# A change to a kernel

A Trainium2 kernel in raw Bass. Each change is traced through the code before it is run; then its result is given, and at the end why.

## The inputs

The reference program's inputs, by name, type and shape:

~~~text
x: float32 [16, 128, 256]
fside_S2_0: float32 [128]
ctx_2048: float32 [16, 128, 256]
g_xattn: float32 [2]
g_ffn: float32 [2]
L0_xattn_k: float32 [16, 256]
L0_ffn_Wr: float32 [256, 8]
L0_ffn_Wg: float32 [8, 256, 176]
L0_ffn_Wu: float32 [8, 256, 176]
L0_ffn_Wd: float32 [8, 176, 256]
L0_ffn_Sg: float32 [256, 704]
L0_ffn_Su: float32 [256, 704]
L0_ffn_Sd: float32 [704, 256]
L0_ffn_Wsg: float32 [256, 1]
L1_ffn_gate_w: float32 [8, 256]
L1_ffn_w_up: float32 [704, 256]
L1_ffn_w_gate: float32 [704, 256]
L1_ffn_w_down: float32 [256, 704]
L1_ffn_up_A: float32 [8, 16, 256]
L1_ffn_up_B: float32 [8, 704, 16]
L1_ffn_gate_A: float32 [8, 16, 256]
L1_ffn_gate_B: float32 [8, 704, 16]
L1_ffn_down_A: float32 [8, 16, 704]
L1_ffn_down_B: float32 [8, 256, 16]
~~~

## The kernel

This version passes the check below. Parts that the changes do not touch are left out, as marked.

~~~python
from contextlib import ExitStack
import concourse.bass as bass
from concourse import mybir
F32 = mybir.dt.float32
F32R = mybir.dt.float32r
BF16 = mybir.dt.bfloat16
I32 = mybir.dt.int32
ALU = mybir.AluOpType
ACT = mybir.ActivationFunctionType
AX_X = mybir.AxisListType.X
P = 128
B = 16
D = 256
DT = D // P
G = 4
BG = B // G
NT = BG * P
NH0, I0 = 16, 8
HALF = I0 // 2
# ... lines 20 to 25 left out
J0 = EJ + SJ
# ... lines 27 to 32 left out
NR = E + 2
HEADS, HD = 16, 16
HH = P // HD
VA = HD + 1
EPS = 1e-5
MASKED = -10000.0
# ... lines 39 to 44 stand in the diff
    def __init__(self, sem):
        self.sem, self.base, self.n = sem, 0, 0
    def mark(self, ins):
        ins.then_inc(self.sem, 1)
        self.n += 1
    def value(self):
        return self.base + self.n
    def enter(self, g, per, start):
        self.base, self.n = g * per + start, 0
# ... lines 54 to 60 stand in the diff
        sem = lambda name: es.enter_context(nc.semaphore(name))
        bank = [es.enter_context(nc.psum_tensor(f"bank{i}", [P, 1024], F32)) for i in range(4)]
        X = sb("X", [P, B, D])
        ident = sb("ident", [P, P])
        identb = sb("identb", [P, P], BF16)
        ones_blk = sb("ones_blk", [P, NH0, I0])
        neg = sb("neg", [P, 4, P], BF16)
        bias_c = sb("bias_c", [P, 1])
        gate_in = sb("gate_in", [P, 4])
        gate = sb("gate", [P, 4])
        ramp = sb("ramp", [P, E])
        wr_sb = sb("wr_sb", [P, DT, NR])
        gw_sb = sb("gw_sb", [P, DT, E])
# ... lines 74 to 87 left out
                at += n
            return views
        (toep, ctxN, ctxT, vN, vT, kv_, zr_, z4, stg_) = carve(
            A1, [NH0 * 2 * P, BG * D, BG * D, BG * D, BG * D, 1024, 1024, 8 * HALF * P, 2 * W0T])
# ... lines 92 to 98 stand in the diff
        z4 = z4.rearrange("p (q i t) -> p q i t", q=8, i=HALF)
        stg = stg_.rearrange("p (u n) -> p u n", u=2)
        yb = [bank[0][:, 0:512], bank[0][:, 512:1024]]
        TV, WB, OB = bank[1], bank[2], bank[3]
# ... lines 103 to 106 left out
        xH = R1[:, r_at:r_at + DT * NT].rearrange("p (k t) -> p k t", k=DT)
        xL = R1[:, r_at + 2 * NT:r_at + 4 * NT].rearrange("p (k t) -> p k t", k=DT)
        hH = R1[:, r_at + 4 * NT:r_at + 6 * NT].rearrange("p (u t) -> p u t", u=2)
        hL = R1[:, r_at + 6 * NT:r_at + 8 * NT].rearrange("p (u t) -> p u t", u=2)
        xn, xT = (A1[:, at:at + BG * D] for at in (NH0 * 2 * P, NH0 * 2 * P + 2 * BG * D))
        xn = xn.rearrange("p (b d) -> p b d", b=BG)
        spread = A1[:, NH0 * 2 * P:NH0 * 2 * P + 2 * NT].rearrange("p (r b t) -> p r b t", r=2, b=BG)
        xT = xT.rearrange("p (k t) -> p k t", k=DT)
# ... lines 115 to 124 left out
        qT = A1[:, 4096:5120].rearrange("p (b k t) -> p b k t", b=BG, k=DT)
        qn = A1[:, 5120:6144].rearrange("p (b d) -> p b d", b=BG)
        kbd_ = A1[:, 7168:15360]
        kbd = kbd_.rearrange("p (r b k h t) -> p r b k h t", r=2, b=2, k=DT, h=HH)
# ... lines 129 to 135 left out
        (dsilu_, dxT_, dcb_, dM2_, dscaled_, dc1_, dc2_, dw_) = carve(
            A1, [2 * NT, G * DT * NT, G * 2 * NT, G * NT, 2 * NT, 2 * NT, 2 * NT, 3 * NT])
        dxT = dxT_.rearrange("p (g k t) -> p g k t", g=G, k=DT)
# ... lines 139 to 144 left out
        dhot = d_tmp.bitcast(BF16).rearrange("p (r b t) -> p r b t", r=2, b=B)
        dsilu, dscaled, dc1, dc2 = (v.rearrange("p (u t) -> p u t", u=2) for v in (dsilu_, dscaled_, dc1_, dc2_))
        (dst_, dmv_, dvar, dtmp, drs, dnb, dlg_, deq_, dl2_, do1_, do2_, drk, dtop, dctok, cT_) = carve(
            A1[:, 31 * NT:], [B * 6, B * 2, B, B, B, B, B * E, B * E, B * E, B * E, B * E, B, 2 * B, 2 * B, P])
        dstat = dst_.rearrange("p (b s) -> p b s", b=B)
        dmv = dmv_.rearrange("p (b s) -> p b s", b=B)
        dlg, deq, dl2, do1, do2 = (v.rearrange("p (b e) -> p b e", b=B) for v in (dlg_, deq_, dl2_, do1_, do2_))
        cT = cT_[0:2 * B, :]
# ... lines 153 to 161 left out
        mneg, mtop, msum, mrcp = (small[0:2 * B, 300 + i:301 + i] for i in range(4))
# ... lines 163 to 167 left out
            EV += [(j, 0), (j - 1, 1)]
        EV.append((SJ - 1, 1))
        NE = len(EV)
        Z_ORDER = (0, 2, 1, 3)
# ... lines 172 to 179 stand in the diff
        dve_step = sem("dve_step")
        ve_ready, sd_ready, ln_ready, vN_ready = sem("ve_ready"), sem("sd_ready"), sem("ln_ready"), sem("vN_ready")
        vtp_ready, vT_ready, bvx_ready, w_ready, t_done = (
            sem("vtp_ready"), sem("vT_ready"), sem("bvx_ready"), sem("w_ready"), sem("t_done"))
        kv_ready, y_ready, z_ready, z4_ready, o_ready, a_done = (
            sem("kv_ready"), sem("y_ready"), sem("z_ready"), sem("z4_ready"), sem("o_ready"), sem("a_done"))
        xturned, xT_ready, xH_ready, xL_ready = sem("xturned"), sem("xT_ready"), sem("xH_ready"), sem("xL_ready")
        logits_ready, expin_ready, exp_ready, spread_ready, spread_turned, comb_ready = (
            sem("logits_ready"), sem("expin_ready"), sem("exp_ready"), sem("spread_ready"), sem("spread_turned"),
            sem("comb_ready"))
        gu_ready, silu_ready, scaled_ready, h_ready, hH_ready, hL_ready, down_done, b_done = (
            sem("gu_ready"), sem("silu_ready"), sem("scaled_ready"), sem("h_ready"), sem("hH_ready"), sem("hL_ready"),
            sem("down_done"), sem("b_done"))
        kbd_zeroed, qT_turned, qT_ready = sem("kbd_zeroed"), sem("qT_turned"), sem("qT_ready")
        kbd_loaded = [sem("kbd_loaded0"), sem("kbd_loaded1")]
        va_loaded = [sem("va_loaded0"), sem("va_loaded1")]
        stg1_loaded = [sem("stg1_loaded0"), sem("stg1_loaded1")]
        w1H_ready, w1L_ready = sem("w1H_ready"), sem("w1L_ready")
        scores_ready, shifted, exp_done, p_turned, pT_ready, pv_done, o_read, c_done = (
            sem("scores_ready"), sem("shifted"), sem("exp_done"), sem("p_turned"), sem("pT_ready"), sem("pv_done"),
            sem("o_read"), sem("c_done"))
        d_logits, tops_ready, tops_turned, topmax_ready, cexp_ready, c_ready, c_back, ctok_ready = (
            sem("d_logits"), sem("tops_ready"), sem("tops_turned"), sem("topmax_ready"), sem("cexp_ready"),
            sem("c_ready"), sem("c_back"), sem("ctok_ready"))
        hot_ready = [sem("hot_ready0"), sem("hot_ready1")]
        dM_turned, dM_ready, dMD_ready = sem("dM_turned"), sem("dM_ready"), sem("dMD_ready")
        dcb_turned, dcb_ready = sem("dcb_turned"), sem("dcb_ready")
        z_psum, zm_ready, zH_ready, zL_ready = sem("z_psum"), sem("zm_ready"), sem("zH_ready"), sem("zL_ready")
        ev_ready, dsilu_ready, dscaled_ready, ch_ready, sum_ready = (
            sem("ev_ready"), sem("dsilu_ready"), sem("dscaled_ready"), sem("ch_ready"), sem("sum_ready"))
        cH_ready, cL_ready, sH_ready, sL_ready, ddown_done = (
            sem("cH_ready"), sem("cL_ready"), sem("sH_ready"), sem("sL_ready"), sem("ddown_done"))
        w_mixed, w_sum, wsH_ready, wsL_ready, dn_ready, d_done = (
# ... lines 213 to 229 stand in the diff
                u = c[1] % 2
                n = c[0] * CH + c[1]
                if not first:
                    sp.wait_ge(wL_ready, n - 1)
                sp.dma_start(stg[:, u, :], w0[n]).then_inc(stg_loaded[u], 16)
# ... lines 235 to 249 stand in the diff
            sp.wait_ge(a_done, 1 + 2 * G)
            if PHASES == 2:
                sp.wait_ge(b_done, 1 + 2 * G)
            def keys(g, r):
                src = ctx_t[bass.ds(g, 1)].rearrange("a p (k b) t -> (a p) b k t", k=DT)
                for h in range(HH):
                    for b in range(2):
                        sp.dma_start(kbd[h * HD:(h + 1) * HD, r, b, :, h, :],
                                     src[h * HD:(h + 1) * HD, 2 * r + b, :, :]).then_inc(kbd_loaded[r], 16)
            def values(g, r):
                sp.dma_start(va[:, r], ctx_one[bass.ds(g * BG + 2 * r, 2)].rearrange("b p h e -> p b h e")
                             ).then_inc(va_loaded[r], 16)
            def weights1(g, r):
                if not isinstance(g, int) or g > 0:
                    sp.wait_ge(w1L_ready, 2 * g + r - 1)
                sp.dma_start(stg1[r], w1[bass.ds(2 * g + r, 1)].rearrange("a p n -> (a p) n")
                             ).then_inc(stg1_loaded[r], 16)
            if PHASES > 2:
                sp.wait_ge(kbd_zeroed, J0 - 1)
# ... lines 269 to 271 left out
                sp.wait_ge(b_done, 1 + 2 * G)
                for r in range(2):
                    weights1(0, r)
                with sp.Fori(0, G - 1) as g:
                    for r in range(2):
                        sp.wait_ge(scores_ready, 8 * g + 4 * r + 4)
                        keys(g + 1, r)
                        weights1(g + 1, r)
                        sp.wait_ge(pv_done, 1 + 8 * g + 4 * r + 4)
                        values(g + 1, r)
                sp.wait_ge(c_done, B)
            if PHASES > 3:
                with sp.Fori(0, G) as g:
                    sp.wait_ge(d_done, 1 + 2 * (g + 1))
                    sp.dma_start(out[bass.ds(g * BG, BG)].rearrange("b p d -> p b d"), X[:, bass.ds(g * BG, BG), :]
                                 ).then_inc(out_stored, 16)
                sp.wait_ge(out_stored, 16 * G)
            else:
                sp.dma_start(out.rearrange("b p d -> p b d"), X[:]).then_inc(out_stored, 16)
# ... lines 291 to 297 stand in the diff
            c.mark(nc.gpsimd.memset(ident[:], 0.0))
            c.mark(nc.gpsimd.memset(ones_blk[:], 1.0))
            c.mark(nc.gpsimd.memset(neg[:], 0.0))
# ... lines 301 to 303 left out
            c.mark(nc.gpsimd.affine_select(out=ones_blk[:], in_=ones_blk[:], compare_op=ALU.is_ge, fill=0.0, base=0,
                                           pattern=[[-I0, NH0], [0, I0]], channel_multiplier=1))
# ... lines 306 to 308 left out
            c.mark(nc.gpsimd.affine_select(out=ones_blk[:], in_=ones_blk[:], compare_op=ALU.is_ge, fill=0.0,
                                           base=I0 - 1, pattern=[[I0, NH0], [0, I0]], channel_multiplier=-1))
            c.mark(nc.gpsimd.tensor_copy(identb[:], ident[:]))
            def split_low(g, c):
                n = g * CH + c
# ... lines 314 to 323 stand in the diff
                for j in range(J0 - 1):
                    nc.gpsimd.memset(kbd_[:, j * 512:(j + 1) * 512], 0.0).then_inc(kbd_zeroed, 1)
            def split_low1(g, r):
                n = 2 * g + r
                pool.wait_ge(w1H_ready, n + 1)
                dst = bass.ds(n * W1C, W1C)
                nc.gpsimd.tensor_tensor(w1L[:, dst], stg1[r], w1H[:, dst].bitcast(F32), ALU.subtract
                                        ).then_inc(w1L_ready, 1)
            if PHASES > 2:
# ... lines 333 to 335 left out
            if PHASES > 3:
                def d_difference(g):
                    nc.gpsimd.tensor_tensor(dMD, dM2[:, bass.ds(g, 1)], dM1[:, bass.ds(g, 1)].bitcast(F32),
                                            ALU.subtract).then_inc(dMD_ready, 1)
                pool.wait_ge(dM_ready, 2 * G)
                d_difference(0)
                with pool.Fori(0, G - 1) as g:
                    pool.wait_ge(zm_ready, 4 * (g + 1))
# ... lines 344 to 350 stand in the diff
                for b in range(BG):
                    nc.scalar.activation(dst[:, b:b + 1, :], X[:, bass.ds(g * BG + b, 1), :], ACT.Identity,
                                         bias=nb[:, b:b + 1], scale=rs[:, b:b + 1]).then_inc(vN_ready, 1)
            def a_prep(g, first=False):
                if not first:
                    act.wait_ge(w_ready, g)
                normed(g, vN)
            def a_turned(g, first=False):
                act.wait_ge(vtp_ready, g + 1)
                if not first:
                    act.wait_ge(kv_ready, NH0 * g)
                for k in range(DT):
                    nc.scalar.activation(vT[:, k * BG:(k + 1) * BG, :], TV[:, k * NT:(k + 1) * NT], ACT.Copy
                                         ).then_inc(vT_ready, 1)
            def split_high(g, c):
                n = g * CH + c
                act.wait_ge(stg_loaded[c % 2], (g * (CH // 2) + c // 2 + 1) * 16)
                nc.scalar.activation(w0H[:, bass.ds(n, 1), :], stg[:, c % 2:c % 2 + 1, :], ACT.Copy).then_inc(wH_ready, 1)
# ... lines 369 to 376 stand in the diff
                if b == 0:
                    act.wait_ge(ln_ready, G * phase + g + 1)
                nc.scalar.activation(dst[:, b:b + 1, :], X[:, bass.ds(g * BG + b, 1), :], ACT.Identity,
                                     bias=nb[:, b:b + 1], scale=rs[:, b:b + 1]).then_inc(vN_ready, 1)
            def b_norm(g, b):
                if b == 0:
                    if isinstance(g, int) and g == 0:
                        act.wait_ge(t_done, G)
# ... lines 385 to 387 left out
            def b_turned(g):
# ... lines 389 to 391 left out
                nc.scalar.activation(xT, TP[:].rearrange("p (k t) -> p k t", k=DT), ACT.Copy).then_inc(xT_ready, 1)
# ... lines 393 to 395 left out
            def b_high_x(g):
                act.wait_ge(xT_ready, g + 1)
                for k in range(DT):
# ... lines 399 to 402 left out
            def b_silu_of(g, j, first=False):
                pr = TAIL if j == J0 - 1 else P
                act.wait_ge(gu_ready, J0 * g + j + 1)
                if not first:
                    act.wait_ge(h_ready, 1 + J0 * g + j - 1)
                nc.scalar.activation(b_silu[0:pr, j % 2], G_[j % 2][0:pr], ACT.Silu).then_inc(silu_ready, 1)
            def b_high(g, j):
                pr = TAIL if j == J0 - 1 else P
                act.wait_ge(h_ready, 1 + J0 * g + j + 1)
                if j >= 2:
                    act.wait_ge(down_done, 1 + J0 * g + j - 1)
                else:
                    act.wait_ge(down_done, 1 + J0 * g)
# ... lines 416 to 447 left out
            if PHASES > 1:
                act.wait_ge(a_done, 1 + 2 * G)
# ... lines 450 to 455 left out
            def c_high(g, r):
                n = 2 * g + r
                act.wait_ge(stg1_loaded[r], 16 * (g + 1))
                nc.scalar.activation(w1H[:, bass.ds(n * W1C, W1C)], stg1[r], ACT.Copy).then_inc(w1H_ready, 1)
# ... lines 460 to 472 left out
            def c_take_q(g, b):
                act.wait_ge(qT_turned, BG * g + b + 1)
                act.wait_ge(scores_ready, 8 * (g - 1) + 2 * b + 2)
                nc.scalar.activation(qT[:, b], TQ.rearrange("p (k t) -> p k t", k=DT), ACT.Copy).then_inc(qT_ready, 1)
# ... lines 477 to 489 left out
            if PHASES > 2:
                act.wait_ge(qT_turned, BG)
                act.wait_ge(b_done, 1 + 2 * G)
# ... lines 493 to 526 left out
            def d_high_x(g):
                for k in range(DT):
                    nc.scalar.activation(xH[:, k], dxT[:, bass.ds(g, 1), k], ACT.Copy).then_inc(xH_ready, 1)
# ... lines 530 to 571 left out
            if PHASES > 3:
                act.wait_ge(c_done, B)
# ... lines 574 to 579 left out
        def _(dve):
# ... lines 581 to 584 left out
            def stats_parts(g, gain):
                def moments():
                    for b in range(BG):
                        step.mark(nc.vector.bn_stats(st[:, b, :], X[:, bass.ds(g * BG + b, 1), :]))
                return [moments] + shift_parts(st, mv, ve[:], sd[:], rs[:], nb[:], gain)
            def shift_parts(st, mv, ve, tmp, rs, nb, gain):
                def guess():
# ... lines 592 to 596 left out
                    link(nc.vector.tensor_scalar(ve, mv[:, :, 1], EPS, None, ALU.add))
                    link(nc.vector.tensor_scalar(rs.bitcast(I32), ve.bitcast(I32), 1, None, ALU.logical_shift_right))
                    link(nc.vector.tensor_scalar(rs.bitcast(I32), rs.bitcast(I32), -1, RSQRT_GUESS, ALU.mult, ALU.add))
                def newton(last=False):
                    link(nc.vector.tensor_tensor(tmp, rs, rs, ALU.mult))
                    link(nc.vector.tensor_tensor(tmp, tmp, ve, ALU.mult))
                    link(nc.vector.tensor_scalar(tmp, tmp, -0.5, 1.5, ALU.mult, ALU.add))
                    if last and gain is not None:
                        link(nc.vector.scalar_tensor_tensor(out=rs, in0=rs, scalar=gain, in1=tmp,
                                                            op0=ALU.mult, op1=ALU.mult))
                    else:
                        link(nc.vector.tensor_tensor(rs, rs, tmp, ALU.mult))
                def shift():
                    newton(True)
                    nc.vector.scalar_tensor_tensor(out=nb, in0=mv[:, :, 0], scalar=-1.0, in1=rs,
                                                   op0=ALU.mult, op1=ALU.mult).then_inc(ln_ready, 1)
                return [guess, newton, newton, shift]
            def stats(g, gain):
                for part in stats_parts(g, gain):
                    part()
            def scale_shift(*args):
# ... lines 618 to 647 stand in the diff
                nc.vector.scalar_tensor_tensor(out=vN, in0=vN, scalar=bias_c[:, 0:1], in1=ctxN,
                                               op0=ALU.mult, op1=ALU.mult).then_inc(bvx_ready, 1)
            def a_skip(g):
                dve.wait_ge(w_ready, g + 1)
                Xg = X[:, bass.ds(g * BG, BG), :]
                link(nc.vector.tensor_tensor(vN, WB[:].rearrange("p (b d) -> p b d", b=BG), ctxN, ALU.mult))
                nc.vector.tensor_tensor(Xg, Xg, vN, ALU.add).then_inc(t_done, 1)
            def a_finish(g):
                for k in range(2):
                    dve.wait_ge(o_ready, 1 + 2 * g + 1 + k)
                    if k == 0:
                        dve.wait_ge(t_done, g + 1)
# ... lines 660 to 687 stand in the diff
                    wide = lambda v: v.unsqueeze(2).to_broadcast([P, n, E])
                    order = ramp[:].unsqueeze(1).to_broadcast([P, n, E])
                    if found is None:
                        link(nc.vector.tensor_reduce(mx, src, AX_X, ALU.max))
# ... lines 692 to 695 left out
                    link(nc.vector.tensor_tensor(eq, eq, order, ALU.mult))
                    link(nc.vector.tensor_reduce(rk, eq, AX_X, ALU.max))
                    link(nc.vector.tensor_tensor(dst, order, wide(rk), ALU.is_equal))
                def second():
                    link(nc.vector.scalar_tensor_tensor(out=l2, in0=dst1, scalar=FAR, in1=lg,
                                                        op0=ALU.mult, op1=ALU.add))
                    first_max(l2, m2, dst2, found)
                return [lambda: first_max(lg, m1, dst1), second]
            def route_parts(g):
                tops = top2(lg[:, :, 0:E], eq, rk[:, :, 0], l2, m1, m2, oh1, oh2)
                def first():
                    dve.wait_ge(logits_ready, g + 1)
                    link(nc.vector.tensor_copy(lg, TP[:, 0:BG * NR].rearrange("p (b e) -> p b e", b=BG)))
                    tops[0]()
                    step.mark(nc.vector.tensor_tensor(es_[:, :, 0:E], lg[:, :, 0:E],
                                                      m1.unsqueeze(2).to_broadcast([P, BG, E]), ALU.subtract))
                    nc.vector.tensor_scalar(es_[:, :, E], lg[:, :, E], -1.0, None, ALU.mult).then_inc(expin_ready, 1)
                def second():
                    tops[1]()
                    link(nc.vector.tensor_tensor(oh1, oh1, oh2, ALU.add))
                def weigh():
                    dve.wait_ge(exp_ready, g + 1)
                    step.mark(nc.vector.tensor_reduce(den[:, 0:BG], es_[:, :, 0:E], AX_X, ALU.add))
                    link(nc.vector.tensor_scalar(den[:, BG:], es_[:, :, E], 1.0, None, ALU.add))
                    link(nc.vector.reciprocal(rcp, den))
                    link(nc.vector.tensor_tensor(oh1, oh1, es_[:, :, 0:E], ALU.mult))
                    link(nc.vector.tensor_tensor(oh1, oh1, rcp[:, 0:BG].unsqueeze(2).to_broadcast([P, BG, E]), ALU.mult))
                def spread_out():
                    step.mark(nc.vector.tensor_copy(spread[:, 0].rearrange("p b (e r) -> p b e r", e=E),
                                                    oh1.unsqueeze(3).to_broadcast([P, BG, E, RANK])))
                    nc.vector.tensor_copy(spread[:, 1], rcp[:, BG:].unsqueeze(2).to_broadcast([P, BG, P])
                                          ).then_inc(spread_ready, 1)
                return [first, second, weigh, spread_out]
            N_ROUTE = 1 + 11 + 1 + 1 + 1 + 1 + 1 + 1 + 1 + 1
            def b_low_x(g):
                for k in range(DT):
# ... lines 732 to 734 left out
            def b_hidden(g, j):
# ... lines 736 to 739 left out
                nc.vector.tensor_tensor(b_scaled[0:pr, j % 2], U_[j % 2][0:pr], b_comb[0:pr, 0 if j < EJ else 1],
                                        ALU.mult).then_inc(scaled_ready, 1)
                dve.wait_ge(silu_ready, J0 * g + j + 1)
                dve.wait_ge(scaled_ready, J0 * g + j + 1)
                nc.vector.tensor_tensor(b_h[0:pr, j % 2], b_silu[0:pr, j % 2], b_scaled[0:pr, j % 2], ALU.mult
                                        ).then_inc(h_ready, 1)
# ... lines 746 to 750 left out
            def b_tiles(g, more):
                if more:
                    beside = dict(zip((1, 2, 3, 4, 5, 12, 13, 14, 15), stats_parts(g + 1, None) + route_parts(g + 1)))
                elif PHASES > 2:
                    beside = dict(zip((5, 6, 7, 8, 9), stats_parts(0, HD ** -0.5)))
                else:
                    beside = {}
# ... lines 758 to 767 left out
            def b_finish(g):
                dve.wait_ge(down_done, 1 + J0 * (g + 1))
                for k in range(2):
                    Xg = X[:, bass.ds(g * BG + 2 * k, 2), :]
                    nc.vector.scalar_tensor_tensor(
                        out=Xg, in0=DN[:, k * 512:(k + 1) * 512].rearrange("p (b d) -> p b d", b=2),
                        scalar=gate[:, 2:3], in1=Xg, op0=ALU.mult, op1=ALU.add).then_inc(b_done, 1)
# ... lines 775 to 786 left out
            def c_finish(g, b):
# ... lines 788 to 791 left out
                nc.vector.scalar_tensor_tensor(out=otmp, in0=O[:, :, 0:HD], scalar=gate[:, 1:2],
                                               in1=r16.unsqueeze(2).to_broadcast([P, HEADS, HD]),
                                               op0=ALU.mult, op1=ALU.mult).then_inc(o_read, 1)
# ... lines 795 to 809 left out
            def d_choose():
# ... lines 811 to 825 left out
                for r, hot in enumerate((do1, do2)):
# ... lines 827 to 830 left out
                    if r == 0:
                        dve.wait_ge(tops_turned, 1)
                        link(nc.vector.tensor_reduce(mtop, bank[2][0:2 * B, 512:512 + P], AX_X, ALU.max))
                        nc.vector.tensor_scalar(mneg, mtop, -1.0, None, ALU.mult).then_inc(topmax_ready, 1)
# ... lines 835 to 837 left out
                nc.vector.tensor_copy(dctok, bank[2][:, 512 + P:512 + P + 2 * B]).then_inc(ctok_ready, 1)
# ... lines 839 to 850 left out
            def d_split_z(g):
                dve.wait_ge(dMD_ready, g + 1)
                for n, r in enumerate(Z_ORDER):
                    dve.wait_ge(z_psum, 2 * g + n % 2 + 1)
                    m = (dM1[:, bass.ds(g, 1)] if r % 2 == 0 else dMD).bitcast(F32)
                    nc.vector.tensor_tensor(dz[r], (U_, G_)[r // 2][0], m, ALU.mult).then_inc(zm_ready, 1)
# ... lines 857 to 885 left out
            def d_mix(g):
                dve.wait_ge(ddown_done, 1 + SJ * (g + 1))
                nc.vector.tensor_tensor(dw[:, 1], bank[2][:, 512:1024], dM1[:, bass.ds(g, 1)].bitcast(F32), ALU.mult
# ... lines 889 to 893 left out
                nc.vector.tensor_tensor(dw[:, 0], dw[:, 0], dM2[:, bass.ds(g, 1)], ALU.mult).then_inc(w_mixed, 1)
                dve.wait_ge(w_mixed, 1 + 4 * g + 4)
                nc.vector.tensor_tensor(dw[:, 2], dw[:, 0], dw[:, 1], ALU.add).then_inc(w_sum, 1)
                dve.wait_ge(wsH_ready, g + 1)
                nc.vector.tensor_tensor(dwL, dw[:, 2], dwH.bitcast(F32), ALU.subtract).then_inc(wsL_ready, 1)
            def d_finish(g):
                dve.wait_ge(dn_ready, 1 + g + 1)
                for k in range(2):
                    Xg = X[:, bass.ds(g * BG + 2 * k, 2), :]
                    nc.vector.scalar_tensor_tensor(
                        out=Xg, in0=DN[:, k * 512:(k + 1) * 512].rearrange("p (b d) -> p b d", b=2),
                        scalar=gate[:, 3:4], in1=Xg, op0=ALU.mult, op1=ALU.add).then_inc(d_done, 1)
# ... lines 906 to 923 left out
                if more:
                    d_first(g + 1)
                d_finish(g)
# ... lines 927 to 941 stand in the diff
            a_finish(G - 1)
            if PHASES > 1:
                b_low_x(0)
# ... lines 945 to 954 left out
            if PHASES > 2:
# ... lines 956 to 964 left out
            if PHASES > 3:
                dve.wait_ge(c_done, B)
# ... lines 967 to 969 left out
                with dve.Fori(0, G - 1) as g:
                    d_tiles(g, True)
                d_tiles(G - 1, False)
# ... lines 973 to 989 stand in the diff
                                          start=True, stop=True)
# ... lines 991 to 996 stand in the diff
                else:
                    pe.wait_ge(z_ready, 1 + NH0 * g)
                y = yb[u]
                n = BG * I0 * I0
                diag, off = toep[:, h, 0:P], toep[:, h, P:2 * P]
                kv0 = kv[:, u, 0:BG].rearrange("p q i j -> p (q i j)")
                kv1 = kv[:, u, BG:2 * BG].rearrange("p q i j -> p (q i j)")
                nc.tensor.matmul(y[:, 0:n], diag, kv0, start=True, stop=False, skip_group_check=True)
                nc.tensor.matmul(y[:, n:2 * n], diag, kv1, start=False, stop=False, skip_group_check=True)
# ... lines 1006 to 1012 stand in the diff
                        for i in range(HALF):
                            mm = nc.tensor.matmul(OB[:, b * D + k * P:b * D + (k + 1) * P], z4[:, k * BG + b, i, :],
                                                  ident[:], start=(i == 0), stop=(i == HALF - 1),
# ... lines 1016 to 1030 stand in the diff
                if isinstance(g, int) and g == 0:
                    pe.wait_ge(t_done, G)
                else:
                    pe.wait_ge(comb_ready, g)
                for k in range(DT):
# ... lines 1036 to 1039 left out
            def b_logits(g):
                pe.wait_ge(xT_ready, g + 1)
                for b in range(BG):
                    for k in range(DT):
                        mm = nc.tensor.matmul(TP[:, b * NR:(b + 1) * NR], xT[:, k, b * P:(b + 1) * P], wr_sb[:, k],
                                              start=(k == 0), stop=(k == DT - 1), skip_group_check=True)
                mm.then_inc(logits_ready, 1)
            def b_spread(g):
                pe.wait_ge(spread_ready, g + 1)
                for r in range(2):
                    for b in range(BG):
                        mm = nc.tensor.transpose(TP[:, (r * BG + b) * P:(r * BG + b + 1) * P], spread[:, r, b],
                                                 ident[:])
                mm.then_inc(spread_turned, 1)
            def b_gate_up(g, j):
# ... lines 1055 to 1059 left out
                else:
                    pe.wait_ge(h_ready, 1 + J0 * g)
                for at, dst in ((0, G_[j % 2]), (2 * P, U_[j % 2])):
# ... lines 1063 to 1065 left out
                    for wX, mX in ((w0H, xH), (w0L, xH), (w0H, xL)):
                        for k in range(DT):
# ... lines 1068 to 1071 left out
            def b_down(g, j):
                pr = TAIL if j == J0 - 1 else P
                if j == 0:
                    pe.wait_ge(b_done, 1 + 2 * g)
# ... lines 1076 to 1083 left out
                mm.then_inc(down_done, 1)
# ... lines 1085 to 1196 left out
            def d_choose():
# ... lines 1198 to 1203 left out
                nc.tensor.transpose(bank[2][0:2 * B, 512:512 + P], dtop, ident[:]).then_inc(tops_turned, 1)
# ... lines 1205 to 1220 left out
            def d_base(g, j):
# ... lines 1222 to 1228 left out
                for at, dst, zr_ in ((0, U_[j % 2], 0), (2 * P, G_[j % 2], 2)):
                    if j >= 2 and zr_ == 2:
                        pe.wait_ge(dscaled_ready, NE * g + at_ev[j - 2, 1] + 1)
                    a = [(tuple(w[:, 0:pr] for w in w1_tile(j, at + k * P, P)), (xH[:, k], xL[:, k]))
                         for k in range(DT)]
# ... lines 1234 to 1246 left out
            def d_down(g, j):
# ... lines 1248 to 1255 left out
                ends = dict(start=(j == 0), stop=(j == SJ - 1), skip=True)
# ... lines 1257 to 1270 left out
            def d_tiles(g, more):
# ... lines 1272 to 1279 left out
                    pe.wait_ge(dscaled_ready, NE * g + at_ev[SJ - 2, 1] + 1)
                    d_adapters_in(g + 1)
                d_down(g, SJ - 2)
                d_down(g, SJ - 1)
# ... lines 1284 to 1299 stand in the diff
                with pe.Fori(0, G - 1) as g:
                    b_tiles(g, True)
                b_tiles(G - 1, False)
            if PHASES > 2:
                pe.wait_ge(b_done, 1 + 2 * G)
# ... lines 1305 to 1310 left out
            if PHASES > 3:
                pe.wait_ge(c_done, B)
# ... lines 1313 to 1320 left out
def kernel(**inputs):
# ... lines 1322 to 1325 left out
    def halves(w):
        return w.reshape(DT, P, -1).transpose(1, 0, 2)
# ... lines 1328 to 1331 left out
    def expert_cols(w):
        w = w.transpose(1, 0, 2).reshape(D, P, EJ).transpose(0, 2, 1)
        return halves(w.reshape(D, -1)).reshape(P, DT, EJ, P)
    def plain_cols(w):
        return halves(padded(w, SJ * P, 1)).reshape(P, DT, SJ, P)
    def rows(w):
        return padded(w, SJ * P, 0).reshape(SJ, P, -1).transpose(1, 0, 2)
    gate0 = np.concatenate([expert_cols(a["L0_ffn_Wg"]), plain_cols(a["L0_ffn_Sg"])], 2)
    up0 = np.concatenate([expert_cols(a["L0_ffn_Wu"]), plain_cols(a["L0_ffn_Su"])], 2)
    down0 = np.concatenate([a["L0_ffn_Wd"].reshape(P, EJ, D), rows(a["L0_ffn_Sd"])], 1)
    tiles = lambda w: w.transpose(2, 0, 1, 3).reshape(w.shape[2], P, -1)
    w0 = np.concatenate([tiles(gate0), tiles(up0), down0.transpose(1, 0, 2)], 2)
    wr = halves(padded(np.concatenate([a["L0_ffn_Wr"], a["L0_ffn_Wsg"]], 1), NR, 1)).reshape(P, -1)
    er_rows = lambda w: w.reshape(P, -1)
    up1, gate1 = plain_cols(a["L1_ffn_w_up"].T), plain_cols(a["L1_ffn_w_gate"].T)
    b_up = padded(er_rows(a["L1_ffn_up_B"].transpose(0, 2, 1)), SJ * P, 1).reshape(P, SJ, P).transpose(1, 0, 2)
    b_gate = padded(er_rows(a["L1_ffn_gate_B"].transpose(0, 2, 1)), SJ * P, 1).reshape(P, SJ, P).transpose(1, 0, 2)
# ... lines 1349 to 1351 left out
    ab = np.concatenate([halves(er_rows(a["L1_ffn_up_A"]).T).reshape(P, -1),
                         halves(er_rows(a["L1_ffn_gate_A"]).T).reshape(P, -1),
                         er_rows(a["L1_ffn_down_B"].transpose(0, 2, 1))], 1)
    w1 = np.concatenate([ab, w1_tiles.transpose(1, 0, 2).reshape(P, -1)], 1).reshape(P, W1K, W1C).transpose(1, 0, 2)
    ctx_one = np.concatenate([a["ctx_2048"].reshape(B, P, HEADS, HD), np.ones((B, P, HEADS, 1), np.float32)], 3)
    gw = halves(a["L1_ffn_gate_w"].T).reshape(P, -1)
# ... lines 1358 to 1365 stand in the diff
    arrays = {k: np.ascontiguousarray(v) for k, v in arrays.items()}
    nc = bacc.Bacc("TRN2", target_bir_lowering=False, num_devices=1)
    args = [nc.dram_tensor("in_" + k, v.shape, mybir.dt.from_np(v.dtype), kind="ExternalInput").ap() for k, v in arrays.items()]
    out = nc.dram_tensor("out", (B, P, D), F32, kind="ExternalOutput").ap()
    flamingo_kernel(nc, *args, out)
    r = run_bass_kernel_spmd(nc, [{"in_" + k: v for k, v in arrays.items()}], core_ids=[0])
    return r.results[0]["out"]
~~~

## The check

Each version is built for the chip and then run in the instruction-level simulator with its race detector on. The run must end, and the outputs must be finite and agree with the reference within bounds. A version can fail by a data race, a semaphore race, a deadlock, NaN or inf, wrong values, a read of memory that it has not written, or a refusal by the build. The simulator fills memory that was never written with NaN and refuses most reads of bytes that still belong to an earlier tile. The race detector takes semaphore waits and drains, with what follows from them, as order. Queue order serves between TensorE's matmuls and transposes, except in the row-tile case below; on another engine it does not order a compute instruction's write after an earlier compute instruction's read, whatever the distance. It also counts as data races, when nothing orders them, two engines on one PSUM bank and 32-partition quadrant, reads included; two matmuls from different row tiles of one tiling mode into one bank and quadrant; and two Pool instructions in which different Q7 cores both read or both write the same 16 partitions, the cores being counted from each operand's start partition. A wait on an engine's compute instruction covers its earlier compute instructions. Most reads of SBUF or PSUM bytes last written under another tensor's name are refused, padding included.

## Change 1, to the kernel above

~~~diff
--- before.py
+++ after.py
@@ -39,6 +39,7 @@
 FAR = -1e30
 LORA_ALPHA = 2.0
 RSQRT_GUESS = 0x5F3759DF
+TOEP_H = 4
 TURN_AT = (2, 4, 6, 7)
 PHASES = 4
 class Count:
@@ -54,7 +55,7 @@
     def leave(self, per, rounds, start):
         assert self.n == per, (self.n, per)
         self.base, self.n = start + per * rounds, 0
-def flamingo_kernel(nc, x, ctx_nat, ctx_t, ctx_one, filt, bias, gates, w0, wr, w1, gw, ramp_in, out):
+def flamingo_kernel(nc, x, ctx_nat, ctx_half, ctx_t, ctx_one, filt, bias, gates, w0, wr, w1, gw, ramp_in, out):
     es = ExitStack()
     with es:
         sb = lambda name, shape, dt=F32: es.enter_context(nc.sbuf_tensor(name, shape, dt))
@@ -92,7 +93,7 @@
         toep = toep.rearrange("p (h c) -> p h c", h=NH0)
         ctxN = ctxN.rearrange("p (b d) -> p b d", b=BG)
         vN = vN.rearrange("p (b d) -> p b d", b=BG)
-        ctxT = ctxT.rearrange("p (q t) -> p q t", t=P)
+        ctxT = ctxT.rearrange("p (s q t) -> p s q t", s=2, q=8)
         vT = vT.rearrange("p (q t) -> p q t", t=P)
         kv = kv_.rearrange("p (u q i j) -> p u q i j", u=2, q=8, i=I0)
         zr = zr_.rearrange("p (u q i j) -> p u q i j", u=2, q=8, i=I0)
@@ -172,8 +173,9 @@
         at_ev = {ev: i for i, ev in enumerate(EV)}
         consts_ready = sem("consts_ready")
         x0_loaded, xrest_loaded = sem("x0_loaded"), sem("xrest_loaded")
-        small_loaded, toep_loaded = sem("small_loaded"), sem("toep_loaded")
-        ctxN_loaded, ctxT_loaded = sem("ctxN_loaded"), sem("ctxT_loaded")
+        gates_loaded, small_loaded, toep_loaded = sem("gates_loaded"), sem("small_loaded"), sem("toep_loaded")
+        ctxN_loaded = sem("ctxN_loaded")
+        ctxT_loaded = [sem("ctxT_loaded0"), sem("ctxT_loaded1")]
         stg_loaded = [sem("stg_loaded0"), sem("stg_loaded1")]
         wH_ready, wL_ready = sem("wH_ready"), sem("wL_ready")
         gate_ready = sem("gate_ready")
@@ -213,17 +215,21 @@
             sem("w_mixed"), sem("w_sum"), sem("wsH_ready"), sem("wsL_ready"), sem("dn_ready"), sem("d_done"))
         out_stored = sem("out_stored")
         block = es.enter_context(nc.Block())
-        CH = 4
+        SPLIT_AT = (2, 6, 10, 14)
+        CH = len(SPLIT_AT)
         @block.sync
         def _(sp):
             sp.dma_start(X[:, 0:BG, :], x[0:BG].rearrange("b p d -> p b d")).then_inc(x0_loaded, 16)
+            sp.dma_start(gate_in[:], gates.partition_broadcast(P)).then_inc(gates_loaded, 16)
+            sp.dma_start(bias_c[:], bias.rearrange("(p a) -> p a", a=1)).then_inc(gates_loaded, 16)
+            for s in range(2):
+                sp.dma_start(ctxT[:, s], ctx_half[0, s]).then_inc(ctxT_loaded[s], 16)
+            sp.dma_start(toep[:, 0:TOEP_H], filt[:, 0:TOEP_H]).then_inc(toep_loaded, 16)
             sp.dma_start(ctxN, ctx_nat[0:BG].rearrange("b p d -> p b d")).then_inc(ctxN_loaded, 16)
-            sp.dma_start(ctxT, ctx_t[0].rearrange("p q t -> p q t")).then_inc(ctxT_loaded, 16)
-            sp.dma_start(bias_c[:], bias.rearrange("(p a) -> p a", a=1)).then_inc(small_loaded, 16)
-            sp.dma_start(gate_in[:], gates.partition_broadcast(P)).then_inc(small_loaded, 16)
+            for h in range(TOEP_H, NH0, TOEP_H):
+                sp.dma_start(toep[:, h:h + TOEP_H], filt[:, h:h + TOEP_H]).then_inc(toep_loaded, 16)
+            sp.dma_start(X[:, BG:B, :], x[BG:B].rearrange("b p d -> p b d")).then_inc(xrest_loaded, 16)
             sp.dma_start(ramp[:], ramp_in.partition_broadcast(P)).then_inc(small_loaded, 16)
-            sp.dma_start(toep, filt).then_inc(toep_loaded, 16)
-            sp.dma_start(X[:, BG:B, :], x[BG:B].rearrange("b p d -> p b d")).then_inc(xrest_loaded, 16)
             sp.dma_start(wr_sb[:], wr.rearrange("p (k n) -> p k n", k=DT)).then_inc(small_loaded, 16)
             sp.dma_start(gw_sb[:], gw.rearrange("p (k n) -> p k n", k=DT)).then_inc(small_loaded, 16)
             def weights(c, first=False):
@@ -235,15 +241,17 @@
             weights((0, 0), True)
             weights((0, 1), True)
             def loads(g, n_chunks, more):
-                for c in range(n_chunks):
-                    weights((g, c + 2))
                 if more:
                     sp.wait_ge(t_done, g + 1)
                     sp.dma_start(ctxN, ctx_nat[bass.ds((g + 1) * BG, BG)].rearrange("b p d -> p b d")
                                  ).then_inc(ctxN_loaded, 16)
-                    sp.wait_ge(z_ready, 1 + NH0 * (g + 1))
-                    sp.dma_start(ctxT, ctx_t[bass.ds(g + 1, 1)].rearrange("a p q t -> (a p) q t")
-                                 ).then_inc(ctxT_loaded, 16)
+                for c in range(n_chunks):
+                    weights((g, c + 2))
+                    if more and c % 2:
+                        s = c // 2
+                        sp.wait_ge(z_ready, 1 + NH0 * g + NH0 // 2 * (s + 1))
+                        sp.dma_start(ctxT[:, s], ctx_half[bass.ds(g + 1, 1), s].rearrange("a p q t -> (a p) q t")
+                                     ).then_inc(ctxT_loaded[s], 16)
             with sp.Fori(0, G - 1) as g:
                 loads(g, CH, True)
             loads(G - 1, J0 - CH * (G - 1) - 2, False)
@@ -291,7 +299,7 @@
                 sp.wait_ge(out_stored, 16)
         @block.gpsimd
         def _(pool):
-            for counted in (y_ready, z_ready, o_ready, a_done, h_ready, down_done, b_done,
+            for counted in (y_ready, z_ready, z4_ready, o_ready, a_done, h_ready, down_done, b_done,
                             o_read, pv_done, ch_ready, ddown_done, w_mixed, dn_ready, d_done):
                 pool.sem_inc(counted, 1)
             c = Count(consts_ready)
@@ -314,10 +322,22 @@
                 pool.wait_ge(wH_ready, n + 1)
                 nc.gpsimd.tensor_tensor(w0L[:, bass.ds(n, 1), :], stg[:, c % 2:c % 2 + 1, :],
                                         w0H[:, bass.ds(n, 1), :].bitcast(F32), ALU.subtract).then_inc(wL_ready, 1)
+            def a_add(g, h):
+                u = h % 2
+                pool.wait_ge(z_ready, 1 + NH0 * g + h + 1)
+                if h == 0:
+                    pool.wait_ge(o_ready, 1 + 2 * g)
+                nc.gpsimd.tensor_tensor(z4[:, :, :, h * I0:(h + 1) * I0], zr[:, u, :, 0:HALF, :],
+                                        zr[:, u, :, HALF:, :], ALU.add).then_inc(z4_ready, 1)
+            def a_adds(g):
+                for h in range(NH0):
+                    a_add(g, h)
+                    if h in SPLIT_AT:
+                        split_low(g, SPLIT_AT.index(h))
             with pool.Fori(0, G - 1) as g:
-                for c in range(CH):
-                    split_low(g, c)
-            for c in range(J0 - CH * (G - 1)):
+                a_adds(g)
+            a_adds(G - 1)
+            for c in range(CH, J0 - CH * (G - 1)):
                 split_low(G - 1, c)
             if PHASES > 2:
                 pool.wait_ge(h_ready, 1 + J0 * (G - 1))
@@ -344,7 +364,7 @@
                     d_difference(g + 1)
         @block.scalar
         def _(act):
-            act.wait_ge(small_loaded, 80)
+            act.wait_ge(gates_loaded, 32)
             nc.scalar.activation(gate[:], gate_in[:], ACT.Tanh).then_inc(gate_ready, 1)
             def normed(g, dst, phase=0):
                 act.wait_ge(ln_ready, G * phase + g + 1)
@@ -369,8 +389,10 @@
             a_prep(0, True)
             a_turned(0, True)
             with act.Fori(0, G - 1) as g:
+                split_high(g, 0)
+                split_high(g, 1)
                 a_prep(g + 1)
-                for c in range(CH):
+                for c in range(2, CH):
                     split_high(g, c)
                 a_turned(g + 1)
             def norm_one(g, b, dst, phase):
@@ -618,30 +640,25 @@
                 for part in shift_parts(*args):
                     part()
             N_STATS = 2 * BG + 1 + 1 + 2 + 3 * 4
-            def a_kv(g, h):
+            def a_kv(g, h, first=False):
                 u = h % 2
                 t0 = h * I0
-                if h >= 2:
+                c = ctxT[:, h // 8, :, t0 % 64:t0 % 64 + I0]
+                if not first:
                     dve.wait_ge(y_ready, 1 + NH0 * g + h - 1)
-                else:
-                    dve.wait_ge(y_ready, 1 + NH0 * g)
                 nc.vector.tensor_tensor(
                     kv[:, u], vT[:, :, t0:t0 + I0].unsqueeze(3).to_broadcast([P, 8, I0, I0]),
-                    ctxT[:, :, t0:t0 + I0].unsqueeze(2).to_broadcast([P, 8, I0, I0]), ALU.mult).then_inc(kv_ready, 1)
-            def a_z(g, h):
+                    c.unsqueeze(2).to_broadcast([P, 8, I0, I0]), ALU.mult).then_inc(kv_ready, 1)
+            def a_z(g, h, first=False):
                 u = h % 2
                 t0 = h * I0
+                c = ctxT[:, h // 8, :, t0 % 64:t0 % 64 + I0]
                 dve.wait_ge(y_ready, 1 + NH0 * g + h + 1)
+                if not first:
+                    dve.wait_ge(z4_ready, NH0 * g + h)
                 nc.vector.tensor_tensor(
                     zr[:, u], yb[u].rearrange("p (q i j) -> p q i j", q=8, i=I0),
-                    ctxT[:, :, t0:t0 + I0].unsqueeze(3).to_broadcast([P, 8, I0, I0]), ALU.mult).then_inc(z_ready, 1)
-            def a_add(g, h):
-                u = h % 2
-                dve.wait_ge(z_ready, 1 + NH0 * g + h + 1)
-                if h == 0:
-                    dve.wait_ge(o_ready, 1 + 2 * g)
-                nc.vector.tensor_tensor(z4[:, :, :, h * I0:(h + 1) * I0], zr[:, u, :, 0:HALF, :],
-                                        zr[:, u, :, HALF:, :], ALU.add).then_inc(z4_ready, 1)
+                    c.unsqueeze(3).to_broadcast([P, 8, I0, I0]), ALU.mult).then_inc(z_ready, 1)
             def a_bias(g):
                 dve.wait_ge(vtp_ready, g + 1)
                 dve.wait_ge(ctxN_loaded, 16 * (g + 1))
@@ -660,28 +677,33 @@
                     Xg = X[:, bass.ds(g * BG + 2 * k, 2), :]
                     nc.vector.tensor_tensor(Xg, Xg, OB[:, k * 512:(k + 1) * 512].rearrange("p (b d) -> p b d", b=2),
                                             ALU.add).then_inc(a_done, 1)
-            def a_next(g):
-                a_skip(g)
-                dve.wait_ge(vT_ready, 2 * g + 2)
-                dve.wait_ge(ctxT_loaded, 16 * (g + 1))
-                a_kv(g, 0)
-                a_kv(g, 1)
             def a_heads(g, more):
                 if more:
                     beside = dict(zip((2, 3, 4, 5, 6), stats_parts(g + 1, gate[:, 0:1])))
                 elif PHASES > 1:
-                    beside = dict(zip((1, 2, 3, 4, 5, 10, 11, 12, 13), stats_parts(0, None) + route_parts(0)))
+                    beside = dict(zip((2, 3, 4, 5, 6, 12, 13, 14, 15), stats_parts(0, None) + route_parts(0)))
                 else:
                     beside = {}
-                for h in range(NH0):
-                    a_z(g, h)
+                for h in range(2, NH0 + 2 if more else NH0):
+                    if h < NH0:
+                        a_z(g, h)
+                    else:
+                        a_z(g + 1, h - NH0)
                     if h + 2 < NH0:
+                        if h + 2 == NH0 // 2:
+                            dve.wait_ge(ctxT_loaded[1], 16 * (g + 1))
                         a_kv(g, h + 2)
-                    a_add(g, h)
+                    elif more:
+                        if h + 2 == NH0:
+                            dve.wait_ge(vT_ready, 2 * (g + 2))
+                            dve.wait_ge(ctxT_loaded[0], 16 * (g + 2))
+                        a_kv(g + 1, h + 2 - NH0)
                     if h in beside:
                         beside[h]()
                     if more and h == 11:
                         a_bias(g + 1)
+                    if more and h == 15:
+                        a_skip(g + 1)
             def top2(lg, eq, rk, l2, m1, m2, dst1, dst2, found=None):
                 n = lg.shape[1]
                 def first_max(src, mx, dst, found=None):
@@ -927,15 +949,22 @@
             dve.wait_ge(x0_loaded, 16)
             dve.wait_ge(gate_ready, 1)
             stats(0, gate[:, 0:1])
-            dve.wait_ge(xrest_loaded, 16)
             a_bias(0)
-            a_next(0)
+            dve.wait_ge(vT_ready, 2)
+            dve.wait_ge(ctxT_loaded[0], 16)
+            for h in range(2):
+                a_kv(0, h, True)
+            a_skip(0)
+            for h in range(2):
+                a_z(0, h, True)
+                a_kv(0, h + 2)
             per = N_STATS + 1
             start = step.value()
+            dve.wait_ge(xrest_loaded, 16)
+            dve.wait_ge(small_loaded, 16 * 3)
             with dve.Fori(0, G - 1) as g:
                 step.enter(g, per, start)
                 a_heads(g, True)
-                a_next(g + 1)
                 a_finish(g)
             step.leave(per, G - 1, start)
             a_heads(G - 1, False)
@@ -973,17 +1002,19 @@
         @block.tensor
         def _(pe):
             pe.wait_ge(consts_ready, 8)
-            def a_turn(g):
+            def a_turn(g, first=False):
                 pe.wait_ge(vN_ready, BG * (g + 1))
-                pe.wait_ge(vT_ready, 2 * g)
+                if not first:
+                    pe.wait_ge(vT_ready, 2 * g)
                 for k in range(DT):
                     for b in range(BG):
                         mm = nc.tensor.transpose(TV[:, (k * BG + b) * P:(k * BG + b + 1) * P],
                                                  vN[:, b, k * P:(k + 1) * P], ident[:])
                 mm.then_inc(vtp_ready, 1)
-            def a_block_sums(g):
+            def a_block_sums(g, first=False):
                 pe.wait_ge(bvx_ready, g + 1)
-                pe.wait_ge(t_done, g)
+                if not first:
+                    pe.wait_ge(t_done, g)
                 ob = ones_blk[:].rearrange("p a b -> p (a b)")
                 for k in range(2):
                     mm = nc.tensor.matmul(WB[:, k * 512:(k + 1) * 512], ob, vN[:, 2 * k:2 * k + 2, :],
@@ -991,6 +1022,7 @@
                 mm.then_inc(w_ready, 1)
             def a_conv(g, h):
                 u = h % 2
+                pe.wait_ge(toep_loaded, 16 * (h // TOEP_H + 1))
                 pe.wait_ge(kv_ready, NH0 * g + h + 1)
                 if h >= 2:
                     pe.wait_ge(z_ready, 1 + NH0 * g + h - 1)
@@ -1006,7 +1038,7 @@
                 nc.tensor.matmul(y[:, n:2 * n], off, kv0, start=False, stop=True, skip_group_check=True
                                  ).then_inc(y_ready, 1)
             def a_sum(g):
-                pe.wait_ge(z4_ready, NH0 * (g + 1))
+                pe.wait_ge(z4_ready, 1 + NH0 * (g + 1))
                 pe.wait_ge(a_done, 1 + 2 * g)
                 for b in range(BG):
                     for k in range(DT):
@@ -1016,15 +1048,19 @@
                                                   skip_group_check=True)
                     if b % 2:
                         mm.then_inc(o_ready, 1)
-            a_turn(0)
-            a_block_sums(0)
-            pe.wait_ge(toep_loaded, 16)
+            a_turn(0, True)
+            a_block_sums(0, True)
+            a_conv(0, 0)
+            a_conv(0, 1)
             with pe.Fori(0, G - 1) as g:
-                for h in range(NH0):
+                for h in range(2, NH0):
                     a_conv(g, h)
-                    if h == 8:
+                    if h == 10:
                         a_turn(g + 1)
-                a_block_sums(g + 1)
+                    if h == 13:
+                        a_block_sums(g + 1)
+                for h in range(2):
+                    a_conv(g + 1, h)
                 a_sum(g)
             def b_turn(g):
                 pe.wait_ge(vN_ready, BG * (G + g + 1))
@@ -1284,16 +1320,16 @@
                 if more:
                     d_base(g + 1, 0)
                 d_adapt(g)
-            for h in range(NH0):
+            for h in range(2, NH0):
                 a_conv(G - 1, h)
                 if PHASES > 1:
-                    if h == 5:
+                    if h == 9:
                         b_turn(0)
-                    if h == 8:
+                    if h == 11:
                         b_logits(0)
-                    if h == 14:
-                        b_spread(0)
             a_sum(G - 1)
+            if PHASES > 1:
+                b_spread(0)
             if PHASES > 1:
                 pe.wait_ge(wL_ready, J0)
                 b_gate_up(0, 0)
@@ -1358,8 +1394,10 @@
     filt = np.lib.stride_tricks.sliding_window_view(np.pad(a["L0_xattn_k"], ((0, 0), (P, 0))), 2 * P, 1)
     filt = filt[:, P:0:-1].transpose(1, 0, 2)
     ctx_t = a["ctx_2048"].reshape(G, BG, P, DT, P).transpose(0, 4, 3, 1, 2).reshape(G, P, DT * BG, P)
+    ctx_half = ctx_t.reshape(G, P, DT * BG, 2, P // 2).transpose(0, 3, 1, 2, 4)
     arrays = {
-        "x": a["x"], "ctx_nat": a["ctx_2048"], "ctx_t": ctx_t, "ctx_one": ctx_one, "filt": filt, "bias": a["fside_S2_0"],
+        "x": a["x"], "ctx_nat": a["ctx_2048"], "ctx_half": ctx_half,
+        "ctx_t": ctx_t, "ctx_one": ctx_one, "filt": filt, "bias": a["fside_S2_0"],
         "gates": np.concatenate([a["g_xattn"], a["g_ffn"]]), "w0": w0, "wr": wr, "w1": w1, "gw": gw,
         "ramp": np.arange(E, 0, -1).astype(np.float32),
     }
~~~

### Trace

1. The diff, hunk by hunk.
- `TOEP_H = 4` and the new input `ctx_half`; `ctxT` is viewed as `[P, 2, 8, 64]`.
- New semaphores `gates_loaded` and `ctxT_loaded[0..1]`; `CH` stays 4.
- SP prologue: reordered; `toep` comes in four DMAs, all on `toep_loaded`; `small_loaded` keeps three DMAs.
- `loads`: the `ctxN` reload moves first; the `ctxT` halves are reloaded after chunks 1 and 3.
- Pool: `z4_ready` is pre-incremented; `a_add` moves here, with `split_low` at h = 2, 6, 10, 14.
- ACT: waits on `gates_loaded` 32; `split_high(g, 0..1)` moves before `a_prep`.
- DVE: `a_kv` and `a_z` read half views, `a_z` waits on `z4_ready`, `a_next` is removed, the head loop is shifted by two, and the prologue is new.
- PE: `first` flags; `a_conv` waits on `toep_loaded`; `a_sum` waits for one more; `a_turn`, `a_block_sums`, `b_turn`, `b_logits` and `b_spread` move.
- Host: `ctx_half` has shape `[G, 2, P, 8, 64]`.

2. Layout. `ctx_half[g, s, p, q, t]` equals `ctx_t[g, p, q, 64*s + t]`. The old view held 8×128 = 1024 elements and the new holds 2×8×64 = 1024. For h = 9, t0 = 72, s = 1 and `t0 % 64` = 8, which is column 72. For h = 15 the slice is 56:64 of half 1, column 120. The indices agree.

3. `gates_loaded` has two DMAs, and ACT waits for the full 32. `bias_c` is read on DVE in `a_bias`, after `dve.wait_ge(gate_ready, 1)`, which follows ACT's wait. `small_loaded` has three DMAs (`ramp`, `wr_sb`, `gw_sb`), and DVE waits for `16 * 3` = 48, the total. PE reads `wr_sb` in `b_logits(0)` after `a_conv(3, h)` has waited on `kv_ready` increments issued after DVE's wait. All three close on totals.

4. `toep_loaded`. The increments come from
`sp.dma_start(toep[:, 0:TOEP_H], filt[:, 0:TOEP_H]).then_inc(toep_loaded, 16)`
and from the loop `for h in range(TOEP_H, NH0, TOEP_H)`, which issues h = 4, 8, 12, each with `.then_inc(toep_loaded, 16)`. Between them SP issues only the `ctxN` load; there is no `sp.wait_ge` before `weights`. So four DMAs are in flight on one semaphore, totalling 64.
The waits are `pe.wait_ge(toep_loaded, 16 * (h // TOEP_H + 1))`: 16 for h = 0..3, 32 for h = 4..7, 48 for h = 8..11, 64 for h = 12..15. The old code had one DMA and one wait for 16.

5. Does a value of 16 mean that `toep[:, 0:4]` has landed? The Trainium skill, "DMA: Bandwidth & Descriptors", states that each DMA engine adds its own +1, that completion is not first-in first-out per issuing engine, and that with two DMAs in flight on one semaphore the later one's early completions can fill the count. Here 16 can be made of, say, twelve increments of chunk 0 and four of chunk 1. Nothing holds chunks 1 to 3 back until PE has passed its wait: SP does not wait on `y_ready` or on `toep_loaded` between them.
The first such wait is in the PE prologue, `a_conv(0, 0)`, which stands before the reads `diag, off = toep[:, h, 0:P], toep[:, h, P:2 * P]`. Could another wait cover the chunk? The next one, `kv_ready >= 1`, follows from `vT_ready`, `ctxT_loaded[0]` and, through `a_bias(0)`, `ctxN_loaded`; of these loads only `ctxN` is issued behind a `toep` DMA, that of chunk 0, and none behind chunks 1 to 3. A wait for less than 64 can therefore be met by different increments where PE does not already know which chunks have landed; 64 is unambiguous. This is a semaphore race, present on every schedule, likely in the prologue.

6. `ctxT_loaded[s]`. Half 0 of group g+1 is issued after `z_ready >= 1 + 16g + 8`, meaning `a_z(g, 7)` is complete; that covers the earlier DVE read `a_kv(g, 7)`. Half 1 is issued after `1 + 16g + 16`, `a_z(g, 15)`, and `a_kv(g, 15)` comes earlier, at loop h = 13. DVE waits for `ctxT_loaded[1] >= 16(g+1)` at h = 6 before `a_kv(g, 8)`, and for `ctxT_loaded[0] >= 16(g+2)` at h = 14. For g = 0 these are 16 and 32; for g = 2, 48 and 64. Each reload is issued after a DVE instruction that follows the previous wait, so one DMA per semaphore is in flight. Closed by the `z_ready` wait.

7. `ctxN`. The reload for g+1 waits for `t_done >= g + 1`, the second instruction of `a_skip(g)`, which follows the reads in `a_bias(g)` and `a_skip(g)`. For g = 0 that is the prologue's `a_skip(0)`, and `a_bias(1)` waits for 32. No overlap remains.

8. `zr` and `z4` across engines. `a_z(g, h)` overwrites `zr[:, u]`, last read by `a_add` of global head n−2, n = 16g + h, which leaves `z4_ready` at 1 + (n−2) + 1 = n. The wait is `NH0 * g + h` = n. For (0, 2) it is 2, the add of head 0; for the wrap `a_z(1, 0)` it is 16, the add of head 14. `a_add` waits for `z_ready >= n + 2`, its own producer. `a_sum(g)` waits for 1 + 16(g+1), all sixteen adds. `a_add(g, 0)` waits for `o_ready >= 1 + 2g`, the end of `a_sum(g−1)`. `zr` and `z4` are SBUF views, legal for Pool, and every operand starts at partition 0, so each core keeps its own 16 partitions.

9. `kv` and `yb`. `a_kv(g, h)` waits for `y_ready >= 1 + n − 1`, the conv of head n−2 that read the same slot. In the prologue `a_kv(0, 2)` waits for 2 and `a_kv(0, 3)` for 3. `a_conv(g+1, 0)` takes the `else` wait `z_ready >= 1 + 16(g+1)`, `a_z(g, 15)`, which covers both `yb` banks. Sound.

10. Cycles in trip g. ACT runs `split_high(g, 0)`, `(g, 1)`, then `a_prep(g+1)`, which needs `ln_ready` from DVE's h = 6, then chunks 2 and 3. Chunk 2's load needs `wL_ready >= 4g + 1` from Pool's h = 2; chunk 3 needs Pool's h = 6. PE's `a_turn(g+1)` at h = 10 then gets `vN_ready`. `a_turned(g+1)` needs `kv_ready >= 16(g+1)`, issued at DVE's h = 13; DVE waits for `vT_ready` at h = 14, after it. `a_bias` at h = 11, `a_block_sums` at PE's h = 13 and `a_skip` at h = 15 chain forward. SP's wait for `z_ready` of head 7 stands after chunk 4g+3 and blocks nothing earlier. `a_z(g+1, 0..1)` need the adds of heads 14 and 15 only; `a_add(g+1, 0)` needs `a_sum(g)`, which needs `a_finish(g−1)`. No cycle appears.

11. Last group. `route_parts(0)` moves to h = 12..15; `logits_ready` comes at PE's h = 11, which needs only `a_kv(3, 11)` and ACT's `xT_ready`. `b_spread(0)` after `a_sum` needs DVE's h = 15. The ACT schedule for this group, the definition of `TP` and the value of `J0` are left out.

12. Weighing. Steps 2, 3 and 6 to 11 show no fault in the printed lines. Steps 4 and 5 show partial waits on a semaphore shared by four DMAs in flight, likely first met at `a_conv(0, 0)`, before any read of `toep`. A wait among them is ambiguous on every schedule, and any unordered read of `toep` would only follow from it. The forecast is a semaphore race on `toep_loaded`.

Verdict before the run: it fails with a semaphore race (chance of passing: 6 in 100).

### Result

The version failed with a semaphore race.

~~~text
SemaphoreRace: PE (I-3757) waits for semaphore $105 toep_loaded >= 32, which can be met by SP (I-59) (incremented it to 32) and also by SP (I-61) (incremented it to 64): on hardware the wait may pass after either.
~~~

## Trying a fix

Step 5 found this: `toep_loaded >= 32` is PE's wait at h = 4; SP I-59 raised the count to 32, SP I-61 to 64. Each chunk gets its own semaphore, waited on at its full 16; this keeps chunked loading.

~~~diff
--- before.py
+++ after.py
@@ -174,5 +174,6 @@
         consts_ready = sem("consts_ready")
         x0_loaded, xrest_loaded = sem("x0_loaded"), sem("xrest_loaded")
-        gates_loaded, small_loaded, toep_loaded = sem("gates_loaded"), sem("small_loaded"), sem("toep_loaded")
+        gates_loaded, small_loaded = sem("gates_loaded"), sem("small_loaded")
+        toep_loaded = [sem(f"toep_loaded{i}") for i in range(NH0 // TOEP_H)]
         ctxN_loaded = sem("ctxN_loaded")
         ctxT_loaded = [sem("ctxT_loaded0"), sem("ctxT_loaded1")]
@@ -225,8 +226,8 @@
             for s in range(2):
                 sp.dma_start(ctxT[:, s], ctx_half[0, s]).then_inc(ctxT_loaded[s], 16)
-            sp.dma_start(toep[:, 0:TOEP_H], filt[:, 0:TOEP_H]).then_inc(toep_loaded, 16)
+            sp.dma_start(toep[:, 0:TOEP_H], filt[:, 0:TOEP_H]).then_inc(toep_loaded[0], 16)
             sp.dma_start(ctxN, ctx_nat[0:BG].rearrange("b p d -> p b d")).then_inc(ctxN_loaded, 16)
             for h in range(TOEP_H, NH0, TOEP_H):
-                sp.dma_start(toep[:, h:h + TOEP_H], filt[:, h:h + TOEP_H]).then_inc(toep_loaded, 16)
+                sp.dma_start(toep[:, h:h + TOEP_H], filt[:, h:h + TOEP_H]).then_inc(toep_loaded[h // TOEP_H], 16)
             sp.dma_start(X[:, BG:B, :], x[BG:B].rearrange("b p d -> p b d")).then_inc(xrest_loaded, 16)
             sp.dma_start(ramp[:], ramp_in.partition_broadcast(P)).then_inc(small_loaded, 16)
@@ -1023,5 +1024,5 @@
             def a_conv(g, h):
                 u = h % 2
-                pe.wait_ge(toep_loaded, 16 * (h // TOEP_H + 1))
+                pe.wait_ge(toep_loaded[h // TOEP_H], 16)
                 pe.wait_ge(kv_ready, NH0 * g + h + 1)
                 if h >= 2:
~~~

Each `toep_loaded` semaphore now receives one DMA's 16 increments, so a wait for 16 means that its four heads have landed, and later trips only repeat a satisfied wait. Three more semaphores are needed; the printed declarations leave room. The larger risk is a fault hidden by the early stop, in the moved adds or in the last group's ACT schedule, which is left out. The printed counts agree, so passing is more likely than not. Chance of passing: 76 in 100.

The patched version passed the check.

The run confirms that the race on `toep_loaded` is gone and that no second fault shows in the simulator; the patched version was not run on a chip. The patch cures the fault: each of the four chunks has its own semaphore, waited for at its full 16. It keeps all four loads in flight and gives up only three more semaphores. Waiting for 64 at the first head would also mend it, but would give up the early start. The edits were tested only together.

## Why change 1 failed

The deciding rule comes from the Trainium skill, "DMA: Bandwidth & Descriptors": each DMA engine adds its own +1, and DMAs in flight on one semaphore can fill each other's count, so a partial multiple of 16 does not say whose data has landed. Before the change one DMA carried all of `toep`, and PE waited for its full 16.

The skill reports stale data on trn2 from this pattern; this version was not run on a chip.

The trace in hindsight. Steps 4 and 5 decided it, and their rule holds.

Step 12 placed the failure "first met at `a_conv(0, 0)`", the wait for 16, and step 5 likewise put it "in the prologue". The message reports the wait for 32, first reached at h = 4. The wait for 16 is not ambiguous here: PE has already waited for `bvx_ready`, which follows `ctxN_loaded`, whose load SP issues right after chunk 0, and by the skill each engine's increment lands only after its earlier writes.

Step 11 stopped at left-out lines (ACT's last-group schedule, `TP`, `J0`). The patched version differs only in the `toep_loaded` lines and passed, so in the simulator those places show no fault.

To carry over. When one load is split into several DMAs so that a consumer can start early, check that each wait is the full count of all DMAs that can be in flight on that semaphore; a wait for less than that needs a semaphore per chunk, or an order that issues the next DMA only after this wait has passed or after the increments that it counts have all arrived, or a waiter that already knows those increments to have landed, as PE does here at the wait for 16.
